# A change to a kernel

A Trainium2 kernel in raw Bass. Each change is traced through the code before it is run; then its result is given, and at the end why.

## The inputs

From the reference program:

~~~python
kernel_name = 'mk_decoder_preln_d1_seqx_r4_6592c0'
~~~

The reference program's inputs, by name, type and shape:

~~~text
x: float32 [32, 100, 256]
ctx_1024: float32 [32, 361, 256]
mask_Bx1x1xS2_if1: int32 [32, 1, 1, 361]
L0_attn_wq: float32 [1024, 256]
L0_attn_wk: float32 [1024, 256]
L0_attn_wv: float32 [1024, 256]
L0_attn_wo: float32 [256, 1024]
L0_xattn_Wq: float32 [256, 256]
L0_xattn_bq: float32 [256]
L0_xattn_Wk: float32 [256, 256]
L0_xattn_bk: float32 [256]
L0_xattn_Wv: float32 [256, 256]
L0_xattn_bv: float32 [256]
L0_xattn_Wo: float32 [256, 256]
L0_xattn_bo: float32 [256]
L0_ffn_centroids: float32 [8, 256]
L0_ffn_w1: float32 [8, 256, 1024]
L0_ffn_b1: float32 [8, 1024]
L0_ffn_w2: float32 [8, 1024, 256]
L0_ffn_b2: float32 [8, 256]
L0_ffn_gamma: float32 [8, 256]
L0_ffn_beta: float32 [8, 256]
~~~

## The kernel

This version passes the check below. Parts that the changes do not touch are left out, as marked.

~~~python
from contextlib import ExitStack
import concourse.bass as bass
from concourse import mybir
F32 = mybir.dt.float32
F32R = mybir.dt.float32r
I32 = mybir.dt.int32
U32 = mybir.dt.uint32
ALU = mybir.AluOpType
ACT = mybir.ActivationFunctionType
AX_X = mybir.AxisListType.X
B, S, D = 32, 100, 256
KD = D // 128
EPS = 1e-5
H1, HD1 = 16, 64
O1 = H1 * HD1
QUAD = 4
QUADS = B // QUAD
QT_TOK = QUAD * S
GH = 4
GB = H1 // GH
GQ = QUAD * GB
ROWS = S * O1 // HD1
NT = O1 // 128
# ... lines 24 to 32 left out
T = 256
# ... lines 34 to 41 left out
def constants(nc, c):
    with nc.semaphore("pool_step") as pool_step, nc.Block() as block:
        @block.gpsimd
        def _(pool):
            pool.memset(c.empty[:, 0:D], 0.0).then_inc(pool_step, 1)
            pool.memset(c.empty[:, D:ROWW], NO_TOKEN).then_inc(pool_step, 1)
            pool.memset(c.ident[:], 0.0).then_inc(pool_step, 1)
# ... lines 49 to 54 left out
            pool.affine_select(out=c.ident[:], in_=c.ident[:], compare_op=ALU.not_equal, fill=1.0, base=0,
                               pattern=[[-1, 128]], channel_multiplier=1).then_inc(pool_step, 1)
            pool.affine_select(out=c.neg_ident[:], in_=c.neg_ident[:], compare_op=ALU.not_equal, fill=-1.0, base=0,
                               pattern=[[-1, 128]], channel_multiplier=1).then_inc(pool_step, 1)
            pool.affine_select(out=c.before[:], in_=c.before[:], compare_op=ALU.is_gt, fill=0.0, base=0,
                               pattern=[[1, S]], channel_multiplier=-1).then_inc(pool_step, 1)
            pool.affine_select(out=c.head_of[:], in_=c.head_of[:], compare_op=ALU.is_ge, fill=0.0, base=0,
                               pattern=[[-HD2, HG]], channel_multiplier=1).then_inc(pool_step, 1)
            pool.wait_ge(pool_step, 12)
            pool.affine_select(out=c.head_of[:], in_=c.head_of[:], compare_op=ALU.is_ge, fill=0.0, base=HD2 - 1,
                               pattern=[[HD2, HG]], channel_multiplier=-1).then_inc(pool_step, 1)
        @block.vector
        def _(dve):
            dve.wait_ge(pool_step, 8)
            dve.tensor_copy(c.ones_r[:], c.ones_f[:])
class Shared:
    pass
def reach(eng, semaphore, value):
    if isinstance(value, int) and value <= 0:
        return
    eng.wait_ge(semaphore, value)
def at_batch(tensor, b, cols):
    if isinstance(b, int):
        return tensor[:, b, cols]
    return tensor[:, bass.ds(b, 1), cols].rearrange("p b d -> p (b d)")
def self_attention(nc, c, x, wqkT, wvT, woT, v_dram, xs):
    with ExitStack() as ctx:
        def sb(name, shape, dt=F32):
            return ctx.enter_context(nc.sbuf_tensor(name, shape, dt))
        def psum(name, shape, dt=F32):
            return ctx.enter_context(nc.psum_tensor(name, shape, dt))
        def sem(name):
            return ctx.enter_context(nc.semaphore(name))
        w_stage = sb("w_stage", [128, 2, KD, O1])
        w_hi = sb("w_hi", [128, 3, KD, O1], F32R)
        w_lo = sb("w_lo", [128, 3, KD, O1], F32R)
        wo_sb = sb("wo_sb", [128, NT, D])
        stats = sb("stats", [S, QUAD, 6])
        mv = sb("mv", [S, QUAD, 2])
        var_eps = sb("var_eps", [S, QUAD])
        rstd = sb("rstd", [S, QUAD])
        xn = sb("xn", [S, QUAD, D])
        x_hi = sb("x_hi", [128, KD, QT_TOK], F32R)
        x_lo = sb("x_lo", [128, KD, QT_TOK], F32R)
        q_t = sb("q_t", [128, 2, ROWS])
        k_t = sb("k_t", [128, 2, ROWS])
        v_tok = sb("v_tok", [S, QUAD, O1])
        v_ext = sb("v_ext", [S, QUAD, H1, HD1 + 1])
# ... lines 103 to 115 stand in the diff
        x_first = sem("x_first")
        x_loaded = sem("x_loaded")
        w_loaded = [sem(f"w_loaded{i}") for i in range(3)]
        w_hi_ready = sem("w_hi_ready")
        w_lo_ready = sem("w_lo_ready")
        wo_loaded = sem("wo_loaded")
        ones_ready = sem("ones_ready")
        stats_ready = sem("stats_ready")
        mv_ready = sem("mv_ready")
        eps_added = sem("eps_added")
        rstd_ready = sem("rstd_ready")
        xn_ready = sem("xn_ready")
        filled = sem("filled")
        drained_act = sem("drained_act")
        drained_dve = sem("drained_dve")
        v_stored = [sem(f"v_stored{i}") for i in range(QUAD)]
        v_loaded = [sem(f"v_loaded{i}") for i in range(QUAD)]
        scores_ready = sem("scores_ready")
        max_ready = sem("max_ready")
        diag_ready = sem("diag_ready")
        shifted_ready = sem("shifted_ready")
        probs_ready = sem("probs_ready")
        pv_ready = sem("pv_ready")
        recip_ready = sem("recip_ready")
        o_ready = sem("o_ready")
        ot_ready = sem("ot_ready")
        ot_copied_act = sem("ot_copied_act")
        ot_copied_dve = sem("ot_copied_dve")
        y_ready = sem("y_ready")
# ... lines 145 to 151 stand in the diff
            for odd in range(2):
                out = dst[64 * odd:64 * odd + 64, :, :].rearrange("p i (s c) -> p i s c", c=H1)[:, :, :, 2 * t + a]
# ... lines 154 to 163 stand in the diff
        block = ctx.enter_context(nc.Block())
        @block.sync
        def _(sp):
            for q in range(QUADS):
                sp.dma_start(c.x[:, QUAD * q:QUAD * (q + 1), 0:D],
                             x[QUAD * q:QUAD * (q + 1)].rearrange("b s d -> s b d")
                             ).then_inc(x_loaded if q else x_first, 16)
            sp.dma_start(wo_sb[:], woT.rearrange("(t p) n -> p t n", p=128)).then_inc(wo_loaded, 16)
            sp.wait_ge(wo_loaded, 16)
            sp.dma_start(xs.rearrange("(k p) d -> p k d", p=128),
                         c.empty[:].unsqueeze(1).to_broadcast([128, SLOTS // 128, ROWW])).then_inc(c.xs_cleared, 16)
            with sp.Fori(0, QUADS) as q:
                for i in range(QUAD):
                    sp.wait_ge(drained_act, q * FILLS + (FX + 2 * i + 2))
                    sp.wait_ge(drained_dve, q * FILLS + (FX + 2 * i + 2))
                    sp.dma_start(v_dram[bass.ds(q * QUAD + i, 1)].rearrange("b s n -> s (b n)"),
                                 v_tok[:, i, :]).then_inc(v_stored[i], 16)
                for i in range(QUAD):
                    sp.wait_ge(v_stored[i], q * 16 + 16)
                    sp.dma_start(v_ext[:, i, :, 0:HD1],
                                 v_dram[bass.ds(q * QUAD + i, 1)].rearrange(
                                     "b s n -> (b s n)").rearrange(
                                     "(h j d) -> j h d", j=S, d=HD1)).then_inc(v_loaded[i], 16)
        @block.scalar
        def _(act):
            for i, (j, w) in enumerate(((2, wvT), (0, wqkT[:, 0:O1]), (1, wqkT[:, O1:2 * O1]))):
                if i >= 2:
                    act.wait_ge(w_lo_ready, i - 1)
                act.dma_start(w_stage[:, i % 2], w.rearrange("(k p) n -> p k n", p=128)).then_inc(w_loaded[i], 16)
                if i == 0:
                    continue
                act.wait_ge(w_loaded[i - 1], 16)
                act.copy(w_hi[:, (i + 1) % 3], w_stage[:, (i - 1) % 2]).then_inc(w_hi_ready, 1)
            act.wait_ge(w_loaded[2], 16)
            act.copy(w_hi[:, 1], w_stage[:, 0]).then_inc(w_hi_ready, 1)
            with act.Fori(0, QUADS) as q:
                for k in range(KD):
                    act.wait_ge(filled, q * FILLS + (k + 1))
                    act.copy(x_hi[:, k], ps_p[k % 2][:, 0:QT_TOK]).then_inc(drained_act, 1)
                for f in range(FX, FV):
                    i, v = (f - FX) // 2, (f - FX) % 2
                    act.wait_ge(filled, q * FILLS + (f + 1))
                    act.copy(v_tok[0:64, i, 512 * v:512 * (v + 1)], ps_p[f % 2][0:64, :]).then_inc(drained_act, 1)
                for f in range(FV, FILLS):
# ... lines 208 to 226 stand in the diff
            pool.memset(v_ext[:, :, :, HD1:HD1 + 1], 1.0).then_inc(ones_ready, 1)
            def inverse_root(q):
                pool.wait_ge(mv_ready, q * QUAD + QUAD)
                pool.sem_inc(pool_passed, 1)
                pool.tensor_scalar(var_eps[:], mv[:, :, 1], EPS, None, ALU.add).then_inc(eps_added, 1)
                pool.wait_ge(eps_added, q + 1)
                pool.tensor_tensor(rstd[:], var_eps[:], c.minus_half[0:S, 0:QUAD], ALU.pow).then_inc(rstd_ready, 1)
            inverse_root(0)
            def quad(q, last):
                for g in range(GQ):
                    pool.wait_ge(max_ready, q * GQ + (g + 1))
                    if g >= 2:
                        pool.wait_ge(shifted_ready, q * GQ + (g - 1))
                    pool.tensor_tensor(diag[:, g % 2],
# ... lines 241 to 247 stand in the diff
            quad(QUADS - 1, True)
        @block.vector
        def _(dve):
            def moments(q):
                for i in range(QUAD):
                    dve.bn_stats(stats[:, i], at_batch(c.x, q * QUAD + i, slice(0, D))).then_inc(stats_ready, 1)
                dve.wait_ge(stats_ready, q * QUAD + QUAD)
                dve.sem_inc(dve_passed, 1)
                for i in range(QUAD):
                    dve.bn_aggr(mv[:, i], stats[:, i]).then_inc(mv_ready, 1)
            def low_bits(i):
                dve.wait_ge(w_hi_ready, i + 1)
                dve.tensor_tensor(w_lo[:, (i + 2) % 3], w_stage[:, i % 2], w_hi[:, (i + 2) % 3].bitcast(F32),
                                  ALU.subtract).then_inc(w_lo_ready, 1)
            dve.wait_ge(x_first, 16)
            moments(0)
            low_bits(0)
            def normalize(q):
                dve.wait_ge(rstd_ready, q + 1)
                for i in range(QUAD):
                    dve.tensor_scalar(xn[:, i], at_batch(c.x, q * QUAD + i, slice(0, D)), mv[:, i, 0:1],
                                      rstd[:, i:i + 1], ALU.subtract, ALU.mult).then_inc(xn_ready, 1)
            normalize(0)
            low_bits(1)
            low_bits(2)
            dve.wait_ge(x_loaded, 16 * (QUADS - 1))
            def quad(q, last):
                for k in range(KD):
                    dve.wait_ge(drained_act, q * FILLS + (k + 1))
                    dve.tensor_tensor(x_lo[:, k], ps_p[k % 2][:, 0:QT_TOK], x_hi[:, k].bitcast(F32),
                                      ALU.subtract).then_inc(drained_dve, 1)
                for f in range(FX, FV):
                    i, v = (f - FX) // 2, (f - FX) % 2
                    dve.wait_ge(filled, q * FILLS + (f + 1))
                    dve.tensor_copy(v_tok[64:S, i, 512 * v:512 * (v + 1)],
                                    ps_p[f % 2][64:S, :]).then_inc(drained_dve, 1)
# ... lines 284 to 322 stand in the diff
            quad(QUADS - 1, True)
        @block.tensor
        def _(pe):
            pe.wait_ge(ones_ready, 1)
            def quad(q):
                pe.wait_ge(xn_ready, q * QUAD + QUAD)
                for k in range(KD):
                    for i in range(QUAD):
                        ins = pe.transpose(ps_p[k % 2][:, S * i:S * (i + 1)], xn[:, i, 128 * k:128 * (k + 1)],
                                           c.ident[0:S, 0:S])
                    ins.then_inc(filled, 1)
                for f in range(FX, FV):
                    i, v = (f - FX) // 2, (f - FX) % 2
                    pe.wait_ge(drained_act, q * FILLS + (f - 1))
                    pe.wait_ge(drained_dve, q * FILLS + (f - 1))
                    if f == FX and isinstance(q, int):
                        pe.wait_ge(w_lo_ready, 1)
                    if f == FX:
                        pe.wait_ge(drained_dve, q * FILLS + KD)
                    for k in range(KD):
                        ins = split3(pe, ps_p[f % 2][0:S, :], x_hi[:, k, S * i:S * (i + 1)],
                                     x_lo[:, k, S * i:S * (i + 1)], w_hi[:, 2, k, 512 * v:512 * (v + 1)],
                                     w_lo[:, 2, k, 512 * v:512 * (v + 1)], k == 0, k == KD - 1)
                    ins.then_inc(filled, 1)
                for f in range(FV, FILLS):
                    t, qk = (f - FV) // 2, (f - FV) % 2
                    if f == FV and isinstance(q, int):
                        pe.wait_ge(w_lo_ready, 3)
                        pe.wait_ge(wo_loaded, 16)
                    pe.wait_ge(drained_act, q * FILLS + (f - 1))
                    pe.wait_ge(drained_dve, q * FILLS + (f - 1))
                    for k in range(KD):
                        ins = split3(pe, ps_p[f % 2][:, 0:QT_TOK], w_hi[:, qk, k, 128 * t:128 * (t + 1)],
                                     w_lo[:, qk, k, 128 * t:128 * (t + 1)], x_hi[:, k], x_lo[:, k],
                                     k == 0, k == KD - 1)
                    ins.then_inc(filled, 1)
# ... lines 359 to 421 stand in the diff
                quad(q)
def paired(eng, emit):
    emit(0, 0, False)
    emit(1, 1, False)
    with eng.Fori(1, B // 2 - 1) as i:
        emit(i * 2, 0, False)
        emit(i * 2 + 1, 1, False)
    emit(B - 2, 0, False)
    emit(B - 1, 1, True)
def row(b):
    return b if isinstance(b, int) else bass.ds(b, 1)
def cross_attention(nc, c, ctx_in, mask, maskT, wq, wk, wv, wo, bq, bk, bv, bo):
    with ExitStack() as ctx:
        def sb(name, shape, dt=F32):
            return ctx.enter_context(nc.sbuf_tensor(name, shape, dt))
        def psum(name, shape, dt=F32):
            return ctx.enter_context(nc.psum_tensor(name, shape, dt))
        def sem(name):
            return ctx.enter_context(nc.semaphore(name))
        KP = KT[0]
        wq_sb = sb("wq2", [128, KD, D])
        wk_st = sb("wk_stage", [128, KD, D])
        wv_st = sb("wv_stage", [128, KD, D])
        wk_hi = sb("wk_hi", [128, KD, D], F32R)
        wk_lo = sb("wk_lo", [128, KD, D], F32R)
        wv_hi = sb("wv_hi", [128, KD, D], F32R)
        wv_lo = sb("wv_lo", [128, KD, D], F32R)
        wo_sb = sb("wo2", [128, KD, D])
        bq_sb = sb("bq", [128, KD])
        bk_sb = sb("bk", [128, KD])
        bv_sb = sb("bv", [KP, D])
        bo_sb = sb("bo", [S, D])
        mask_t = sb("mask_t", [KP, 3, B], I32)
        key_live = sb("key_live", [KP, 3, B])
        key_bias = sb("key_bias", [KP, 3, B])
        mask_i = sb("mask_i", [S, 2, S2], I32)
        mask_f = sb("mask_f", [S, 2, S2])
# ... lines 459 to 474 left out
        v_ext = sb("v_ext2", [KP, 2, 3, H2, 32])
        masked = sb("masked", [S, 2, S2])
        row_max = sb("row_max2", [S, 2, 4])
        diag = sb("diag2", [S, 2, 4, S], F32R)
        probs = sb("probs2", [KP, 2, 3, 4 * S])
        recip = sb("recip2", [S, H2])
        o_raw = sb("o_raw", [128, 4 * S])
        o_norm = sb("o_norm2", [S, D])
        o_t = sb("o_t2", [128, KD * S])
        ps_p = [psum(f"psb_p{i}", [128, 512]) for i in range(2)]
        ps_s = [psum(f"psb_s{i}", [128, 512]) for i in range(2)]
        ps_t = [psum(f"psb_t{i}", [128, 512]) for i in range(2)]
        ps_o = psum("psb_o", [128, 512])
        ps_f = psum("psb_f", [128, 512])
# ... lines 489 to 514 left out
        scores_ready = sem("scores2_ready")
        max_ready = sem("max2_ready")
        diag_ready = sem("diag2_ready")
        shifted_ready = sem("shifted2_ready")
        probs_ready = sem("probs2_ready")
        pv_ready = sem("pv2_ready")
        raw_copied = sem("raw_copied")
        raw_turned = sem("raw_turned")
        recip_ready = sem("recip2_ready")
        o_ready = sem("o2_ready")
        ot_ready = sem("ot2_ready")
        ot_copied = sem("ot2_copied")
        y_ready = sem("y2_ready")
# ... lines 528 to 532 left out
        def bank(pp, f):
            return ps_p[(FILLS * pp + f) % 2]
# ... lines 535 to 542 left out
        def _(sp):
            for dst, src in ((wk_st, wk), (wv_st, wv), (wq_sb, wq), (wo_sb, wo)):
                sp.dma_start(dst[:], src.rearrange("(k p) n -> p k n", p=128)).then_inc(w_loaded, 16)
            sp.dma_start(bq_sb[:], bq).then_inc(w_loaded, 16)
            sp.dma_start(bk_sb[:], bk).then_inc(w_loaded, 16)
            sp.dma_start(bv_sb[:], bv.rearrange("(o n) -> o n", o=1).to_broadcast([KP, D])).then_inc(w_loaded, 16)
            sp.dma_start(bo_sb[:], bo.rearrange("(o n) -> o n", o=1).to_broadcast([S, D])).then_inc(w_loaded, 16)
# ... lines 550 to 552 left out
            def load(pb, p, _):
# ... lines 554 to 564 left out
                sp.dma_start(mask_i[:, p, :], m.to_broadcast([S, S2])).then_inc(mask_loaded[p], 16)
            paired(sp, load)
        @block.gpsimd
        def _(pool):
# ... lines 569 to 571 left out
            pool.memset(v_ext[:, :, :, :, HD2:32], 0.0).then_inc(pad_ready, 1)
# ... lines 573 to 579 left out
            def ln_step(pb):
                pool.wait_ge(mv_ready, pb + 1)
                pool.sem_inc(pool_passed, 1)
                pool.tensor_scalar(var_eps[:], mv[:, 1:2], EPS, None, ALU.add).then_inc(eps_added, 1)
                pool.wait_ge(eps_added, pb + 1)
                pool.tensor_tensor(rstd[:], var_eps[:], c.minus_half[0:S, 0:1], ALU.pow).then_inc(rstd_ready, 1)
            def mask_step(pb, pp):
# ... lines 587 to 591 left out
                pool.tensor_copy(v_ext[:, pp, :, :, HD2:HD2 + 1].rearrange("p k h o -> p k (h o)"),
                                 live.to_broadcast([KP, 3, H2])).then_inc(ones_ready, 1)
            def bo_step(pb):
                pool.wait_ge(xn_ready, pb + 1)
                xb = at_batch(c.x, pb, slice(0, D))
                pool.tensor_tensor(xb, xb, bo_sb[:], ALU.add).then_inc(bo_added, 1)
            def place(pb, pp, g):
                pool.wait_ge(q_split, 2 * pb + 2)
                for src, dst in ((q_hi, qd_hi), (q_lo, qd_lo)):
                    pool.tensor_tensor(dst[:, pp, g], src[:, S * g:S * (g + 1)].unsqueeze(1).to_broadcast([128, HG, S]),
                                       c.head_of[:].unsqueeze(2).to_broadcast([128, HG, S]),
                                       ALU.mult).then_inc(qd_ready, 1)
            def diagonal(b, u):
                pool.wait_ge(max_ready, b * H2 + 4 * (u + 1))
                reach(pool, shifted_ready, b * 12 + 3 * (u - 1))
                pool.tensor_tensor(diag[:, u % 2], c.neg_ident[0:S, 0:S].unsqueeze(1).to_broadcast([S, 4, S]),
                                   row_max[:, u % 2].unsqueeze(2).to_broadcast([S, 4, S]),
# ... lines 609 to 631 left out
        def _(act):
# ... lines 633 to 655 left out
            def exps(b, u, kt):
                if kt == 0:
                    reach(act, pv_ready, b * 4 + (u - 1))
                i = 3 * u + kt
                act.wait_ge(shifted_ready, b * 12 + (i + 1))
                act.sem_inc(act_passed, 1)
                bias = key_bias[0:KT[kt], kt, b:b + 1] if isinstance(b, int) else key_bias[0:KT[kt], kt, bass.ds(b, 1)]
                act.activation(probs[0:KT[kt], u % 2, kt], ps_t[i % 2][0:KT[kt], 0:4 * S], ACT.Exp,
                               bias=bias, scale=HD2 ** -0.5).then_inc(probs_ready, 1)
            def raw_out(b):
                act.wait_ge(pv_ready, b * 4 + 4)
                act.copy(o_raw[:], ps_o[:, 0:4 * S]).then_inc(raw_copied, 1)
            def turned_out(b):
                act.wait_ge(ot_ready, b + 1)
                act.copy(o_t[:], ps_f[:, 0:KD * S]).then_inc(ot_copied, 1)
# ... lines 671 to 701 left out
        def _(dve):
            for j, (hi, lo, st) in enumerate(((wk_hi, wk_lo, wk_st), (wv_hi, wv_lo, wv_st))):
                dve.wait_ge(w_hi_ready, j + 1)
                dve.tensor_tensor(lo[:], st[:], hi[:].bitcast(F32), ALU.subtract).then_inc(w_lo_ready, 1)
            def norm_stats(pb):
                dve.bn_stats(stats[:], at_batch(c.x, pb, slice(0, D))).then_inc(stats_ready, 1)
# ... lines 708 to 710 left out
            def normalize(pb):
                dve.wait_ge(rstd_ready, pb + 1)
                dve.tensor_scalar(xn[:], at_batch(c.x, pb, slice(0, D)), mv[:, 0:1], rstd[:], ALU.subtract,
# ... lines 714 to 725 left out
            def keys(pb, pp):
                for g in range(KD):
                    dve.wait_ge(drained_act, pb * NA + ACT_OF[K0 + g])
                    dve.scalar_tensor_tensor(out=k_lo[:, pp, g], in0=bank(pp, K0 + g)[:, 0:S2E],
                                             scalar=bk_sb[:, g:g + 1], in1=k_hi[:, pp, g].bitcast(F32),
                                             op0=ALU.add, op1=ALU.subtract).then_inc(drained_dve, 1)
            def values(pb, pp):
                for kt in range(3):
                    dve.wait_ge(filled, pb * FILLS + (V0 + kt + 1))
                    n = KT[kt]
                    dve.tensor_tensor(v_ext[0:n, pp, kt, :, 0:HD2],
                                      bank(pp, V0 + kt)[0:n, 0:D].rearrange("p (h d) -> p h d", h=H2),
                                      bv_sb[0:n, :].rearrange("p (h d) -> p h d", h=H2),
                                      ALU.add).then_inc(drained_dve, 1)
            def maximum(b, p, h):
# ... lines 741 to 744 left out
                dve.wait_ge(scores_ready, b * H2 + (h + 1))
                dve.sem_inc(dve_passed, 1)
                dve.tensor_tensor_reduce(masked[:, h % 2], ps_s[h % 2][0:S, 0:S2], mask_f[:, p], 1.0, -3.0e38,
                                         ALU.add, ALU.max,
                                         row_max[:, (h // 4) % 2, h % 4:h % 4 + 1]).then_inc(max_ready, 1)
# ... lines 750 to 752 left out
            def quotients(b):
                o = ps_f[0:S, 0:H2 * 32].rearrange("p (h d) -> p h d", h=H2)
                dve.wait_ge(raw_turned, b + 1)
                dve.reciprocal(recip[:], o[:, :, HD2]).then_inc(recip_ready, 1)
                dve.wait_ge(recip_ready, b + 1)
                dve.tensor_tensor(o_norm[:].rearrange("p (h d) -> p h d", h=H2), o[:, :, 0:HD2],
                                  recip[:].unsqueeze(2).to_broadcast([S, H2, HD2]), ALU.mult).then_inc(o_ready, 1)
            def residual(b):
                dve.wait_ge(y_ready, b + 1)
                dve.wait_ge(bo_added, b + 1)
                xb = at_batch(c.x, b, slice(0, D))
                dve.tensor_tensor(xb, ps_f[0:S, 0:D], xb, ALU.add).then_inc(x2_ready, 1)
# ... lines 765 to 799 left out
        def _(pe):
# ... lines 801 to 804 left out
            def context(pb, pp):
                reach(pe, ctx_loaded[pp], (pb - pp) * 16 + 32)
                for k in range(KD):
                    bank_free(pe, pb, C0 + k)
                    for kt in range(3):
                        ins = pe.transpose(bank(pp, k)[:, KT0[kt]:KT0[kt] + KT[kt]],
                                           c_tok[0:KT[kt], pp, kt, 128 * k:128 * (k + 1)],
                                           c.ident[0:KT[kt], 0:KT[kt]])
                    ins.then_inc(filled, 1)
            def turn_x(pb, pp):
                bank_free(pe, pb, XT)
                pe.wait_ge(xn_ready, pb + 1)
                for k in range(KD):
                    ins = pe.transpose(bank(pp, XT)[:, S * k:S * (k + 1)], xn[:, 128 * k:128 * (k + 1)],
                                       c.ident[0:S, 0:S])
# ... lines 820 to 828 left out
            def keys(pb, pp):
                pe.wait_ge(drained_dve, pb * ND + DVE_OF[1])
                for g in range(KD):
                    bank_free(pe, pb, K0 + g)
                    for k in range(KD):
                        cols = slice(128 * g, 128 * (g + 1))
# ... lines 835 to 837 left out
            def values(pb, pp):
                for kt in range(3):
                    bank_free(pe, pb, V0 + kt)
                    rows = slice(KT0[kt], KT0[kt] + KT[kt])
# ... lines 842 to 845 left out
            def scores(b, p, h):
# ... lines 847 to 850 left out
                reach(pe, max_ready, b * H2 + (h - 1))
                pe.matmul(ps_s[h % 2][0:S, 0:S2E], qd_hi[:, p, h // HG, h % HG, :], k_hi[:, p, h // HG],
                          start=True, stop=True).then_inc(scores_ready, 1)
            def shifted(b, p, u, kt):
                if u == 0 and kt == 0:
                    pe.wait_ge(drained_dve, b * ND + DVE_OF[K0 + 1])
                g, heads = u // 2, slice(4 * (u % 2), 4 * (u % 2) + 4)
                i, n = 3 * u + kt, KT[kt]
                reach(pe, probs_ready, b * 12 + (i - 1))
                rows = slice(KT0[kt], KT0[kt] + n)
                out = ps_t[i % 2][0:n, 0:4 * S]
                split3(pe, out, k_hi[:, p, g, rows], k_lo[:, p, g, rows],
                       qd_hi[:, p, g, heads].rearrange("p h s -> p (h s)"),
                       qd_lo[:, p, g, heads].rearrange("p h s -> p (h s)"), True, False)
                if kt == 0:
                    pe.wait_ge(diag_ready, b * 4 + (u + 1))
                pe.matmul(out, c.ones_r[0:S, 0:n], diag[:, u % 2].rearrange("p h s -> p (h s)"),
                          start=False, stop=True).then_inc(shifted_ready, 1)
            def weighted(b, p, u):
# ... lines 870 to 873 left out
                for kt in range(3):
                    pe.wait_ge(probs_ready, b * 12 + (3 * u + kt + 1))
                    n = KT[kt]
                    for h in range(4):
                        ins = pe.matmul(ps_o[32 * h:32 * (h + 1), S * u:S * (u + 1)], v_ext[0:n, p, kt, 4 * u + h, :],
                                        probs[0:n, u % 2, kt, S * h:S * (h + 1)], start=(kt == 0), stop=(kt == 2))
                ins.then_inc(pv_ready, 1)
            def turn_raw(b):
                pe.wait_ge(raw_copied, b + 1)
                reach(pe, x2_ready, b)
                for u in range(4):
                    ins = pe.transpose(ps_f[0:S, 128 * u:128 * (u + 1)], o_raw[:, S * u:S * (u + 1)], c.ident[:])
                ins.then_inc(raw_turned, 1)
            def turn_out(b):
                pe.wait_ge(o_ready, b + 1)
                for k in range(KD):
                    ins = pe.transpose(ps_f[:, S * k:S * (k + 1)], o_norm[:, 128 * k:128 * (k + 1)],
                                       c.ident[0:S, 0:S])
                ins.then_inc(ot_ready, 1)
            def project(b):
                pe.wait_ge(ot_copied, b + 1)
                for k in range(KD):
                    ins = pe.matmul(ps_f[0:S, 0:D], o_t[:, S * k:S * (k + 1)], wo_sb[:, k, :],
                                    start=(k == 0), stop=(k == KD - 1))
                ins.then_inc(y_ready, 1)
# ... lines 899 to 960 left out
def route(nc, c, centT, xs):
    with ExitStack() as ctx:
        def sb(name, shape, dt=F32):
            return ctx.enter_context(nc.sbuf_tensor(name, shape, dt))
        def psum(name, shape, dt=F32):
            return ctx.enter_context(nc.psum_tensor(name, shape, dt))
# ... lines 967 to 995 left out
        ps_x = [psum(f"psc_x{i}", [128, 512]) for i in range(4)]
        ps_a = [psum(f"psc_a{i}", [128, 512]) for i in range(2)]
        ps_b = psum("psc_b", [128, 512])
        ps_n = psum("psc_n", [128, 512])
# ... lines 1000 to 1020 left out
        def _(pool):
            pool.iota(c.x[:, :, D:ROWW].rearrange("s b o -> s (b o)"), pattern=[[S, B]], base=0, channel_multiplier=1,
                      allow_small_or_imprecise_dtypes=True).then_inc(tables_ready, 1)
            pool.iota(first_w[:], pattern=[[-1, E]], base=E, channel_multiplier=0,
# ... lines 1025 to 1027 left out
            pool.iota(steps[:], pattern=[[T, MAXT]], base=0, channel_multiplier=0,
                      allow_small_or_imprecise_dtypes=True).then_inc(tables_ready, 1)
            pool.iota(tile_no[:], pattern=[[1, TILES + 1]], base=0, channel_multiplier=0,
                      allow_small_or_imprecise_dtypes=True).then_inc(tables_ready, 1)
            pool.wait_ge(mv_ready, B)
            pool.tensor_scalar(var_eps[:], mv[:, :, 1], EPS, None, ALU.add).then_inc(eps_added, 1)
# ... lines 1034 to 1052 left out
        def _(pe):
            def turn(q):
# ... lines 1055 to 1057 left out
                for k in range(KD):
                    for i in range(QUAD):
                        ins = pe.transpose(ps_x[2 * (q % 2) + k][:, S * i:S * (i + 1)],
                                           feats[:, q % 2, i, 128 * k:128 * (k + 1)], c.ident[0:S, 0:S])
# ... lines 1062 to 1082 left out
        def _(dve):
# ... lines 1084 to 1109 left out
            def over_e(t):
                return t.unsqueeze(2).to_broadcast([S, B, E])
            def over_b(t):
                return t.unsqueeze(1).to_broadcast([S, B, E])
# ... lines 1114 to 1118 left out
            link(dve.tensor_tensor(best[:], best[:], over_b(nan_w[:]), ALU.add))
# ... lines 1120 to 1123 left out
            src, step, k = totals, 1, 0
            while step < B:
                dst = scan[k % 2]
                dve.tensor_copy(dst[:, 0:step], src[:, 0:step])
                link(dve.tensor_tensor(dst[:, step:B], src[:, step:B], src[:, 0:B - step], ALU.add))
                src, step, k = dst, 2 * step, k + 1
            link(dve.tensor_tensor(more[:], src[:, B - 1].unsqueeze(2).to_broadcast([S, E, MAXT]),
                                   steps[:].unsqueeze(1).to_broadcast([S, E, MAXT]), ALU.is_gt))
            link(dve.tensor_reduce(n_tiles[:], more[:], AX_X, ALU.add))
            end, step, j = n_tiles, 1, 0
            while step < E:
                dst = ends[j % 2]
                dve.tensor_copy(dst[:, 0:step], end[:, 0:step])
                link(dve.tensor_tensor(dst[:, step:E], end[:, step:E], end[:, 0:E - step], ALU.add))
# ... lines 1138 to 1140 left out
            link(dve.tensor_tensor(pos[:], src[:], totals[:], ALU.subtract))
            link(dve.tensor_tensor(pos[:], ps_b[0:S, 0:B * E].rearrange("p (b e) -> p b e", e=E), pos[:], ALU.add))
            link(dve.tensor_tensor(pos[:], pos[:], over_b(start[:]), ALU.add))
            link(dve.tensor_tensor(pos[:], pos[:], onehot[:], ALU.mult))
            link(dve.tensor_reduce(slot_f[:], pos[:], AX_X, ALU.add))
            dve.tensor_copy(slot[:], slot_f[:]).then_inc(slot_ready, 1)
            link(dve.tensor_tensor(past[:], end[0:1].unsqueeze(1).to_broadcast([1, TILES + 1, E]),
                                   tile_no[:].unsqueeze(2).to_broadcast([1, TILES + 1, E]), ALU.is_le))
            link(dve.tensor_reduce(expert_f[:], past[:], AX_X, ALU.add))
            link(dve.tensor_scalar(expert_f[:], expert_f[:], float(E - 1), None, ALU.min))
            dve.tensor_copy(c.tile_expert[:], expert_f[:])
def experts(nc, c, xs, w1, w2, gamma, beta, b1, b2, centroids, out):
    with ExitStack() as ctx:
        def sb(name, shape, dt=F32):
            return ctx.enter_context(nc.sbuf_tensor(name, shape, dt))
        def psum(name, shape, dt=F32):
            return ctx.enter_context(nc.psum_tensor(name, shape, dt))
# ... lines 1158 to 1184 left out
        ps_x = psum("psd_x", [128, KD * T])
        ps_h = [psum(f"psd_h{i}", [128, 512]) for i in range(4)]
        ps_y = [psum(f"psd_y{i}", [128, 512]) for i in range(NH)]
# ... lines 1188 to 1211 left out
        y_ready = sem("y4_ready")
# ... lines 1213 to 1227 left out
        def _(sp):
            def load_rows(j, p):
                reach(sp, xf_ready, j - 1)
                reach(sp, token_ready, j - 1)
                src = xs[j * T:(j + 1) * T, :] if isinstance(j, int) else xs[bass.ds(j * T, T), :]
                sp.dma_start(rows[:, p], src.rearrange("(t r) d -> r t d", r=128)).then_inc(rows_loaded[p], 16)
# ... lines 1234 to 1237 left out
            sp.dma_start(cen[:], centroids.rearrange("(o e) d -> o e d", o=1).to_broadcast([128, E, D])
                         ).then_inc(tables, 16)
            sp.dma_start(b2_sb[:], b2.rearrange("(o e) d -> o e d", o=1).to_broadcast([128, E, D])
# ... lines 1241 to 1252 left out
        def _(pool):
            def inverse_root(n):
                pool.wait_ge(mv_ready, n * NH + NH)
                pool.sem_inc(pool_passed, 1)
                pool.tensor_scalar(var_eps[:], mv[:, :, 1], EPS, None, ALU.add).then_inc(eps_added, 1)
                pool.wait_ge(eps_added, n + 1)
                pool.tensor_tensor(rstd[:], var_eps[:], c.minus_half[:, 0:NH], ALU.pow).then_inc(rstd_ready, 1)
            def prepare(j, p):
# ... lines 1261 to 1263 left out
                pool.tensor_tensor(xf[:, p], rows[:, p, :, 0:D], feats[:], ALU.add).then_inc(xf_ready, 1)
# ... lines 1265 to 1308 left out
        def _(dve):
            dve.wait_ge(tables, 16 * 5)
            def moments(n, src):
                for t in range(NH):
                    dve.bn_stats(stats[:, t], src[:, t, 0:D]).then_inc(stats_ready, 1)
# ... lines 1314 to 1317 left out
            def normalize(n, dst, src, ready):
                dve.wait_ge(rstd_ready, n + 1)
                for t in range(NH):
                    ins = dve.tensor_scalar(dst[:, t], src[:, t, 0:D], mv[:, t, 0:1], rstd[:, t:t + 1], ALU.subtract,
# ... lines 1322 to 1335 left out
            def weigh(j, p):
                e = expert_of(dve, j)
                reach(dve, ez_ready, j)
                dve.tensor_tensor(prod[:], feats[:], cen[:, bass.ds(e, 1), :].to_broadcast([128, NH, D]),
                                  ALU.mult).then_inc(prod_ready, 1)
                dve.wait_ge(prod_ready, j + 1)
                dve.tensor_reduce(z[:], prod[:], AX_X, ALU.add).then_inc(z_ready, 1)
# ... lines 1343 to 1347 left out
                dve.tensor_scalar(ez[:], ez[:], 1.0, None, ALU.add).then_inc(alpha_step, 1)
                dve.wait_ge(alpha_step, 2 * j + 1)
                dve.reciprocal(alpha[:, p], ez[:]).then_inc(alpha_step, 1)
# ... lines 1351 to 1354 left out
            def step(j, p, last):
# ... lines 1356 to 1358 left out
                for f in range(1, NF, 2):
# ... lines 1360 to 1362 left out
                    dve.tensor_scalar(hid[:, f], ps_h[f % 4][:, 0:T], b1_sb[:, f, bass.ds(e, 1)], 0.0, ALU.add,
# ... lines 1364 to 1374 left out
                for t in range(NH):
                    dve.wait_ge(y_filled, NH * j + (t + 1))
                    dve.tensor_tensor(y[:, t], ps_y[t][:, 0:D], b2_sb[:, bass.ds(e, 1), :].rearrange(
                        "p o d -> p (o d)"), ALU.add).then_inc(y_ready, 1)
                for t in range(NH):
                    dve.wait_ge(y_ready, NH * j + (t + 1))
                    dve.scalar_tensor_tensor(out=res[:, p, t], in0=y[:, t], scalar=alpha[:, p, t:t + 1],
                                             in1=xf[:, p, t], op0=ALU.mult, op1=ALU.add).then_inc(res_ready, 1)
            over_tiles(dve, step)
        @block.tensor
        def _(pe):
            def turn(j, p):
                pe.wait_ge(xhat_ready, j + 1)
                reach(pe, h_in_ready, j)
                for k in range(KD):
                    for t in range(NH):
                        ins = pe.transpose(ps_x[:, T * k + 128 * t:T * k + 128 * (t + 1)],
                                           xhat[:, t, 128 * k:128 * (k + 1)], c.ident[:])
                ins.then_inc(turned, 1)
            turn(0, 0)
            def step(j, p, last):
# ... lines 1396 to 1407 left out
                reach(pe, y_ready, NH * j)
# ... lines 1409 to 1414 left out
def build(nc, ins, out):
    c = Shared()
    with ExitStack() as ctx:
        def sb(name, shape, dt=F32):
            return ctx.enter_context(nc.sbuf_tensor(name, shape, dt))
        c.x = sb("x_all", [S, B, ROWW])
        c.ident = sb("ident", [128, 128])
        c.neg_ident = sb("neg_ident", [128, 128])
        c.ones_f = sb("ones_f", [128, 128])
        c.ones_r = sb("ones_r", [128, 128], F32R)
        c.before = sb("before", [S, S])
# ... lines 1426 to 1428 left out
        xs = nc.dram_tensor("routed_rows", (SLOTS, ROWW), F32, kind="Internal").ap()
# ... lines 1430 to 1471 left out
    arrays, ins = {}, {}
# ... lines 1473 to 1475 left out
        ins[name] = nc.dram_tensor(f"in_{name}", v.shape, _mybir.dt.from_np(v.dtype), kind="ExternalInput").ap()
# ... lines 1477 to 1480 left out
~~~

## The check

Each version is built for the chip and then run in the instruction-level simulator with its race detector on. The run must end, and the outputs must be finite and agree with the reference within bounds. A version can fail by a data race, a semaphore race, a deadlock, NaN or inf, wrong values, a read of memory that it has not written, or a refusal by the build. The simulator fills memory that was never written with NaN and refuses most reads of bytes that still belong to an earlier tile.

## Change 1, to the kernel above

~~~diff
--- before.py
+++ after.py
@@ -103,13 +103,13 @@
         row_max = sb("row_max", [S, 2, GH])
         diag = sb("diag", [S, 2, GH, S], F32R)
         probs = sb("probs", [S, 2, GH * S])
-        recip = sb("recip", [S, GH])
+        recip = sb("recip", [S, 2, GH])
         o_norm = sb("o_norm", [S, 2, GH * HD1])
         o_t = sb("o_t", [128, 2, ROWS // 2])
         ps_p = [psum(f"ps_p{i}", [128, 512]) for i in range(2)]
         ps_s = [psum(f"ps_s{i}", [128, 512]) for i in range(2)]
         ps_t = [psum(f"ps_t{i}", [128, 512]) for i in range(2)]
-        ps_o = psum("ps_o", [128, 512])
+        ps_o = [psum("ps_o", [128, 512]), ps_p[1]]
         ps_ot = psum("ps_ot", [128, 512])
         dve_passed = sem("dve_passed_a")
         pool_passed = sem("pool_passed_a")
@@ -145,7 +145,16 @@
         x1_ready = sem("x1_ready")
         FX, FV = KD, KD + 2 * QUAD
         FILLS = FV + 2 * NT
-        TAIL = 4
+        ROUNDS = GQ // 2
+        TAIL = 3
+        def batch_of(g):
+            return 2 * (g // (2 * GB)) + g % 2
+        def quarter_of(g):
+            return g % (2 * GB) // 2
+        def in_round(r):
+            return (2 * r, 2 * r + 1) if 0 <= r < ROUNDS else ()
+        def last_round_of_pair(r):
+            return 0 <= r < ROUNDS and r % GB == GB - 1
         def spread(copy, f, a):
             t, dst = (f - FV) // 2, (q_t if (f - FV) % 2 == 0 else k_t)
             src = ps_p[f % 2][64 * a:64 * a + 64, 0:QT_TOK].rearrange("p (i s) -> p i s", s=S)
@@ -154,10 +163,10 @@
                 ins = copy(out, src[:, odd::2, :])
             return ins
         def copy_ot(copy, g, a):
-            src = ps_ot[64 * a:64 * a + 64, 0:2 * S].rearrange("p (w k two) -> p w k two", w=2, two=2)
+            src = ps_ot[64 * a:64 * a + 64, 2 * S * (g % 2):2 * S * (g % 2 + 1)].rearrange("p (w k two) -> p w k two", w=2, two=2)
             for odd in range(2):
-                base = (g % GB) * GH * S // 2
-                out = o_t[64 * odd:64 * odd + 64, (g // GB) % 2, base:base + GH * S // 2].rearrange(
+                base = quarter_of(g) * GH * S // 2
+                out = o_t[64 * odd:64 * odd + 64, g % 2, base:base + GH * S // 2].rearrange(
                     "p (w a k) -> p w a k", w=2, a=2)[:, :, a, :]
                 ins = copy(out, src[:, :, :, odd])
             return ins
@@ -208,19 +217,17 @@
                     act.wait_ge(filled, q * FILLS + (f + 1))
                     ins = spread(act.copy, f, 0)
                     ins.then_inc(drained_act, 1)
-                for j in range(GQ + TAIL):
-                    if 0 <= j - 1 < GQ:
-                        g = j - 1
+                for r in range(ROUNDS + TAIL):
+                    for g in in_round(r - 1):
                         act.wait_ge(shifted_ready, q * GQ + (g + 1))
                         if g >= 2:
                             act.wait_ge(pv_ready, q * GQ + (g - 1))
                         act.activation(probs[:, g % 2], ps_t[g % 2][0:S, 0:GH * S], ACT.Exp,
                                        scale=HD1 ** -0.5).then_inc(probs_ready, 1)
-                    if 0 <= j - 3 < GQ:
-                        g = j - 3
-                        act.wait_ge(ot_ready, q * GQ + (g + 1))
-                        if g >= 2 * GB and g % GB == 0:
-                            act.wait_ge(y_ready, q * QUAD + (g // GB - 1))
+                    for g in in_round(r - 2):
+                        act.wait_ge(ot_ready, q * GQ + (g - g % 2 + 2))
+                        if g == 2 * GB:
+                            act.wait_ge(y_ready, q * QUAD + 2)
                         copy_ot(act.copy, g, 0).then_inc(ot_copied_act, 1)
         @block.gpsimd
         def _(pool):
@@ -241,7 +248,7 @@
                                        c.neg_ident[0:S, 0:S].unsqueeze(1).to_broadcast([S, GH, S]),
                                        row_max[:, g % 2].unsqueeze(2).to_broadcast([S, GH, S]),
                                        ALU.mult).then_inc(diag_ready, 1)
-                    if g == 6 and not last:
+                    if g == 7 and not last:
                         inverse_root(q + 1)
             with pool.Fori(0, QUADS - 1) as q:
                 quad(q, False)
@@ -284,39 +291,38 @@
                 for f in range(FV, FILLS):
                     dve.wait_ge(filled, q * FILLS + (f + 1))
                     spread(dve.tensor_copy, f, 1).then_inc(drained_dve, 1)
-                for j in range(GQ + TAIL):
-                    if j < GQ:
-                        g = j
+                for r in range(ROUNDS + TAIL):
+                    for g in in_round(r):
                         dve.wait_ge(scores_ready, q * GQ + (g + 1))
                         if g >= 2:
                             dve.wait_ge(diag_ready, q * GQ + (g - 1))
                         dve.reduce_max(row_max[:, g % 2], ps_s[g % 2][0:S, 0:GH * S].rearrange(
                             "p (h j) -> p h j", h=GH), AX_X).then_inc(max_ready, 1)
-                    if 0 <= j - 2 < GQ:
-                        g = j - 2
+                    for g in in_round(r - 2):
                         dve.wait_ge(pv_ready, q * GQ + (g + 1))
-                        o = ps_o[0:S, 0:GH * (HD1 + 1)].rearrange("p (h d) -> p h d", h=GH)
-                        dve.reciprocal(recip[:], o[:, :, HD1]).then_inc(recip_ready, 1)
+                        o = ps_o[g % 2][0:S, 0:GH * (HD1 + 1)].rearrange("p (h d) -> p h d", h=GH)
+                        dve.reciprocal(recip[:, g % 2], o[:, :, HD1]).then_inc(recip_ready, 1)
                         dve.wait_ge(recip_ready, q * GQ + (g + 1))
                         if g >= 2:
                             dve.wait_ge(ot_ready, q * GQ + (g - 1))
                         dve.tensor_tensor(o_norm[:, g % 2].rearrange("p (h d) -> p h d", h=GH), o[:, :, 0:HD1],
-                                          recip[:].unsqueeze(2).to_broadcast([S, GH, HD1]),
+                                          recip[:, g % 2].unsqueeze(2).to_broadcast([S, GH, HD1]),
                                           ALU.mult).then_inc(o_ready, 1)
-                    if 0 <= j - 3 < GQ:
-                        g = j - 3
-                        dve.wait_ge(ot_ready, q * GQ + (g + 1))
-                        if g >= 2 * GB and g % GB == 0:
-                            dve.wait_ge(y_ready, q * QUAD + (g // GB - 1))
+                    for g in in_round(r - 3):
+                        if last_round_of_pair(r - 3):
+                            i = batch_of(g)
+                            dve.wait_ge(y_ready, q * QUAD + (i - i % 2 + 2))
+                            xb = at_batch(c.x, q * QUAD + i, slice(0, D))
+                            dve.tensor_tensor(xb, ps_p[0][0:S, D * (i % 2):D * (i % 2 + 1)], xb,
+                                              ALU.add).then_inc(x1_ready, 1)
+                    for g in in_round(r - 2):
+                        dve.wait_ge(ot_ready, q * GQ + (g - g % 2 + 2))
+                        if g == 2 * GB:
+                            dve.wait_ge(y_ready, q * QUAD + 2)
                         copy_ot(dve.tensor_copy, g, 1).then_inc(ot_copied_dve, 1)
-                    if 0 <= j - 4 < GQ and (j - 4) % GB == GB - 1:
-                        i = (j - 4) // GB
-                        dve.wait_ge(y_ready, q * QUAD + (i + 1))
-                        xb = at_batch(c.x, q * QUAD + i, slice(0, D))
-                        dve.tensor_tensor(xb, ps_p[i % 2][0:S, 0:D], xb, ALU.add).then_inc(x1_ready, 1)
-                    if j == 6 and not last:
+                    if r == 3 and not last:
                         moments(q + 1)
-                    if j == 9 and not last:
+                    if r == 5 and not last:
                         normalize(q + 1)
             with dve.Fori(0, QUADS - 1) as q:
                 quad(q, False)
@@ -359,63 +365,64 @@
                 pe.wait_ge(drained_act, q * FILLS + FILLS)
                 pe.wait_ge(drained_dve, q * FILLS + FILLS)
                 def head(src, g, h):
-                    i, lo = g // GB, 64 * ((g // GB) % 2)
-                    r = ((g % GB) * GH + h) * S
+                    i = batch_of(g)
+                    lo, r = 64 * (i % 2), (quarter_of(g) * GH + h) * S
                     return src[lo:lo + 64, i // 2, r:r + S]
-                for j in range(GQ + TAIL):
-                    if j < GQ:
-                        g = j
-                        if g >= 2:
-                            pe.wait_ge(max_ready, q * GQ + (g - 1))
-                        for h in range(GH):
+                for r in range(ROUNDS + TAIL):
+                    pair = in_round(r)
+                    if pair and r >= 1:
+                        pe.wait_ge(max_ready, q * GQ + 2 * r)
+                    for h in range(GH):
+                        for g in pair:
                             ins = pe.matmul(ps_s[g % 2][0:S, S * h:S * (h + 1)], head(q_t, g, h), head(k_t, g, h),
                                             start=True, stop=True)
-                        ins.then_inc(scores_ready, 1)
-                    if 0 <= j - 1 < GQ:
-                        g = j - 1
+                            if h == GH - 1:
+                                ins.then_inc(scores_ready, 1)
+                    for g in in_round(r - 2):
+                        i = batch_of(g)
+                        if quarter_of(g) == 0:
+                            pe.wait_ge(v_loaded[i], q * 16 + 16)
+                        pe.wait_ge(probs_ready, q * GQ + (g + 1))
                         if g >= 2:
-                            pe.wait_ge(probs_ready, q * GQ + (g - 1))
+                            pe.wait_ge(o_ready, q * GQ + (g - 1))
                         for h in range(GH):
+                            ins = pe.matmul(ps_o[g % 2][0:S, (HD1 + 1) * h:(HD1 + 1) * (h + 1)],
+                                            probs[:, g % 2, S * h:S * (h + 1)],
+                                            v_ext[:, i, quarter_of(g) * GH + h, :], start=True, stop=True)
+                        ins.then_inc(pv_ready, 1)
+                    pair = in_round(r - 1)
+                    if pair and r >= 2:
+                        pe.wait_ge(probs_ready, q * GQ + 2 * (r - 1))
+                    for h in range(GH):
+                        for g in pair:
                             pe.matmul(ps_t[g % 2][0:S, S * h:S * (h + 1)], head(k_t, g, h), head(q_t, g, h),
                                       start=(h == 0), stop=False, skip_group_check=True)
+                    for g in pair:
                         pe.wait_ge(diag_ready, q * GQ + (g + 1))
-                        ins = pe.matmul(ps_t[g % 2][0:S, 0:GH * S], c.ones_r[0:S, 0:S],
-                                        diag[:, g % 2].rearrange("p h j -> p (h j)"), start=False, stop=True,
-                                        skip_group_check=True)
-                        ins.then_inc(shifted_ready, 1)
-                    if 0 <= j - 2 < GQ:
-                        g = j - 2
-                        if g % GB == 0:
-                            pe.wait_ge(v_loaded[g // GB], q * 16 + 16)
-                        pe.wait_ge(probs_ready, q * GQ + (g + 1))
-                        if g >= 1:
-                            pe.wait_ge(o_ready, q * GQ + g)
-                        for h in range(GH):
-                            ins = pe.matmul(ps_o[0:S, (HD1 + 1) * h:(HD1 + 1) * (h + 1)],
-                                            probs[:, g % 2, S * h:S * (h + 1)],
-                                            v_ext[:, g // GB, (g % GB) * GH + h, :], start=True, stop=True)
-                        ins.then_inc(pv_ready, 1)
-                    if 0 <= j - 3 < GQ:
-                        g = j - 3
+                        pe.matmul(ps_t[g % 2][0:S, 0:GH * S], c.ones_r[0:S, 0:S],
+                                  diag[:, g % 2].rearrange("p h j -> p (h j)"), start=False, stop=True,
+                                  skip_group_check=True).then_inc(shifted_ready, 1)
+                    for g in in_round(r - 3):
+                        if last_round_of_pair(r - 3):
+                            i = batch_of(g)
+                            pe.wait_ge(ot_copied_act, q * GQ + (2 * (r - 3) + 2))
+                            pe.wait_ge(ot_copied_dve, q * GQ + (2 * (r - 3) + 2))
+                            if i >= 2:
+                                pe.wait_ge(x1_ready, q * QUAD + 2)
+                            heads = o_t[:, i % 2, :].rearrange("p (s t) -> p t s", t=NT)
+                            for t in range(NT):
+                                ins = pe.matmul(ps_p[0][0:S, D * (i % 2):D * (i % 2 + 1)], heads[:, t, :],
+                                                wo_sb[:, t, :], start=(t == 0), stop=(t == NT - 1))
+                            ins.then_inc(y_ready, 1)
+                    for g in in_round(r - 2):
                         pe.wait_ge(o_ready, q * GQ + (g + 1))
-                        if g >= 1:
-                            pe.wait_ge(ot_copied_act, q * GQ + g)
-                            pe.wait_ge(ot_copied_dve, q * GQ + g)
+                        if g >= 2:
+                            pe.wait_ge(ot_copied_act, q * GQ + (g - g % 2))
+                            pe.wait_ge(ot_copied_dve, q * GQ + (g - g % 2))
                         for w in range(2):
-                            ins = pe.transpose(ps_ot[:, S * w:S * (w + 1)], o_norm[:, g % 2, 128 * w:128 * (w + 1)],
-                                               c.ident[0:S, 0:S])
+                            ins = pe.transpose(ps_ot[:, 2 * S * (g % 2) + S * w:2 * S * (g % 2) + S * (w + 1)],
+                                               o_norm[:, g % 2, 128 * w:128 * (w + 1)], c.ident[0:S, 0:S])
                         ins.then_inc(ot_ready, 1)
-                    if 0 <= j - 4 < GQ and (j - 4) % GB == GB - 1:
-                        i = (j - 4) // GB
-                        pe.wait_ge(ot_copied_act, q * GQ + (j - 3))
-                        pe.wait_ge(ot_copied_dve, q * GQ + (j - 3))
-                        if i >= 2:
-                            pe.wait_ge(x1_ready, q * QUAD + (i - 1))
-                        heads = o_t[:, i % 2, :].rearrange("p (s t) -> p t s", t=NT)
-                        for t in range(NT):
-                            ins = pe.matmul(ps_p[i % 2][0:S, 0:D], heads[:, t, :], wo_sb[:, t, :],
-                                            start=(t == 0), stop=(t == NT - 1))
-                        ins.then_inc(y_ready, 1)
                 pe.wait_ge(x1_ready, q * QUAD + QUAD)
             quad(0)
             with pe.Fori(1, QUADS) as q:
~~~

### Trace

**1. Hunks.** Constants: GB=4, GQ=16, ROUNDS=8, TAIL=3, so r runs 0..10. FILLS=26.
- H1: `recip` becomes [S,2,GH]. `ps_o` becomes a pair, and `ps_o[1]` is the bank `ps_p[1]`.
- H2: helpers. Round r holds g=2r and 2r+1. `batch_of`: g 0..7 alternate batches 0,1; g 8..15 alternate 2,3. `quarter_of`=g%8//2.
- H3: `copy_ot` reads `ps_ot` columns 200·(g%2) onward and writes `o_t[:, g%2]`.
- H4: ACT runs exp for round r-1 and `copy_ot` for round r-2.
- H5: Pool runs `inverse_root` at g==7.
- H6: DVE order is max(r), recip/o_norm(r-2), residual(r-3) from `ps_p[0]` halves, copy(r-2), moments at r=3, normalize at r=5.
- H7: PE order is scores(r), pv(r-2), shifted(r-1), projection(r-3), transposes(r-2).

**2. Indices.** For g=5: batch 1, quarter 2, `lo`=64, `i//2`=0, `o_t` slot 1, base 400. For g=14: batch 2, quarter 3, `lo`=0, `i//2`=1, slot 0, base 600, ending at 800=ROWS//2. The slot g%2 equals i%2, which the projection reads. `ps_ot` uses columns 0..399 and `ps_p[0]` uses 0..255 and 256..511. All indices are in range, and every quarter of each batch is written once.

**3. Interleaved scores and shifted matmuls.** Even g reads partitions 0..63 and odd g reads 64..127, so they are different row tiles. The Trainium skill's "PSUM — Partial Sum Buffer" forbids two row tiles in one bank at once. Here they go to `ps_s[0]`/`ps_s[1]` and `ps_t[0]`/`ps_t[1]`, and each bank always keeps its own row tile. `start=(h == 0)` clears bits only in its own bank. Heads 1..3 overwrite clear columns and the `ones_r` matmul adds onto columns 0..399.
- Reuse of `ps_s`: `max_ready ≥ 2r` covers g=2r-2 and 2r-1.
- Reuse of `ps_t`: `probs_ready ≥ 2(r-1)` covers round r-2's exps.
- `scores_ready` counts g+1 in order, since matmuls complete in program order ("TensorE: Matmul & The Clock Gate").

**4. `ps_o[1]` = `ps_p[1]`: does it clash with the fills?** The first pv write (g=1, r=2) follows `drained_act`/`drained_dve ≥ q*FILLS+FILLS`. The next quad's transpose k=1 writes the bank after `pe.wait_ge(o_ready, q*GQ+16)` for g=15, which fires after the last DVE read of it. The projection now uses only `ps_p[0]`. The alias is closed on both sides.

**5. pv, probs, recip, o_norm.**
- pv(g) waits `o_ready ≥ g-1`, meaning o_norm(g-2), the last reader of the same `ps_o` bank, has completed.
- exp(g) waits `pv_ready ≥ g-1` before reusing `probs[:, g%2]`.
- `recip[:, g%2]` was last read by o_norm(g-2). The chain o_norm(g-2) → `o_ready` → pv(g) → `pv_ready ≥ g+1` → reciprocal(g) orders it by semaphores.
- `o_norm[:, g%2]` waits `ot_ready ≥ g-1`.
- `v_loaded[i]` is waited at g=0,1,8,9, for batches 0,1,2,3.

**6. `ps_ot` holds both groups in one bank: can PE write while a copy reads?** Copies for g=2m and 2m+1 wait `ot_ready ≥ 2m+2`, so both transposes are done. The transposes for pair m+1 wait both `ot_copied ≥ 2m+2`, so all four copies are done. ACT reads partitions 0..63 and DVE 64..127, which are different quadrants. Across quads g=0,1 have no wait, but the projection at r=10 waited `ot_copied ≥ 16` on both engines. No overlap remains.

**7. `ps_p[0]` projection and residual.** `last_round_of_pair` holds for rounds 3 and 7, so r=6 and r=10.
- r=6: PE waits `ot_copied ≥ 8`, then writes i=0 and i=1. Group 0 has finished accumulating before group 1's `start` clears the bank's bits, and the clear leaves data intact.
- DVE waits `y_ready ≥ q*4+2` for both residuals, so it reads only after both groups.
- r=10: PE waits `x1_ready ≥ q*4+2` and DVE waits `y_ready ≥ q*4+4`.
- The next quad's write follows `x1_ready ≥ q*4+4`.
- Each residual has one PSUM input.

**8. `o_t` overwrite.** g=8 and g=9 overwrite slots 0 and 1, copied at r=6. The wait `y_ready ≥ q*4+2` at `g == 2*GB` sits before both on each queue. PE gives y=2 at r=6, before the transposes of g=8,9. Across quads, copy(g=0) follows `ot_ready`, which fires after the earlier projection matmuls on PE.

**9. Deadlock test, round r.**
- PE scores(r) needs max(r-1), first in DVE's r-1, which needs only scores(r-1) and diag(r-2).
- pv(r-2) needs exp(r-2), issued at ACT's r-1 after shifted(r-2) from PE's r-1. ACT's preceding copy(r-4) needs transposes from PE's r-2. It also needs o_norm(r-3), from DVE's r-1.
- shifted(r-1) needs diag(r-1), which needs max(r-1) and shifted(r-2), both earlier.
- transposes(r-2) need o_norm(r-2) from DVE's r. That sits after max(r), fed by PE's scores(r), and needs pv(r-2), both issued earlier in PE's r.
- They also need copy(r-3): ACT issues it at r-1 after exp(r-2), and DVE at r-1.
- ACT's exp(r-1) at r needs shifted(r-1) and pv(r-2), both in PE's r ahead of the transposes.
- r=6: the projection needs copies of round 3, issued at r=5. DVE's residual waits on y=2, and PE reaches it without needing DVE's later steps of r=6.
- r=10: the projection needs copies of round 7 from r=9 and x1=2 from r=6.

Every wait points backward or to an earlier point of the same round, so no cycle forms.

**10. Layer norm prefetch.** Pool stops after diag(7) at `mv_ready ≥ (q+1)*4+4`. diag(7) needs max(7) from DVE's r=3. DVE's r=3 then runs o_norm(round 1), copy(round 1) and moments. Those need PE's r=3, whose shifted(round 2) needs diag(4), diag(5), issued before the stop. diag(7) needs `shifted_ready ≥ 6`, also from PE's r=3. So moments runs and Pool goes on to diag(8). normalize at r=5 finds `rstd_ready ≥ q+2`. It overwrites `xn` long after this quad's transposes, which are ordered through `filled` and the scores waits. It touches batches of quad q+1, while the residual touches quad q.

**11. Counts per quad.** scores, max, diag, shifted, probs, pv, recip, o, ot and both `ot_copied` semaphores gain 16 each. y and x1 gain 4. Each has a single incrementing engine. PSUM stays at eight banks and `recip` grows 16 bytes per partition.

**12. Weighing.** No fault was found in indices, accumulation bits, bank sharing or wait order. The riskiest new access is the DVE read of `ps_p[0]` halves beside PE's second projection group. It is closed by `dve.wait_ge(y_ready, q * QUAD + (i - i % 2 + 2))`, and its reverse is closed by `pe.wait_ge(x1_ready, q * QUAD + 2)`. The version should pass.

Verdict before the run: it passes the check (chance of passing: 88 in 100).

### Result

The version passed the check.

## Why change 1 passed

A near version failed with a data race:

~~~text
PsumBankConflict: PSUM bank conflict (core 0): DVE READ(ps_ot) and the earlier PE WRITE(ps_ot) both use PSUM bank 7, partitions 64-95, and nothing orders them: the earlier instruction is PE instruction #208 and engine DVE is only synchronized with PE instructions through #206.
Prior Instruction I-1578 :  PE Matmult out=[dt.float32@ps_ot_set+300:[[512, 128], [1, 100]]] in=[dt.float32@ident_set:[[128, 100], [1, 100]], dt.float32@o_norm_set+384:[[512, 100], [1, 128]]] start_tensor_calc=True stop_tensor_calc=True is_transpose=True tile_size=(128, 128) tile_position=(0, 0)  update:S[ot_ready]++1
[cut]
~~~

From that version to this one:

~~~diff
--- before.py
+++ after.py
@@ -226,5 +226,5 @@
                                        scale=HD1 ** -0.5).then_inc(probs_ready, 1)
                     for g in in_round(r - 2):
-                        act.wait_ge(ot_ready, q * GQ + (g + 1))
+                        act.wait_ge(ot_ready, q * GQ + (g - g % 2 + 2))
                         if g == 2 * GB:
                             act.wait_ge(y_ready, q * QUAD + 2)
@@ -312,10 +312,10 @@
                         if last_round_of_pair(r - 3):
                             i = batch_of(g)
-                            dve.wait_ge(y_ready, q * QUAD + (i + 1))
+                            dve.wait_ge(y_ready, q * QUAD + (i - i % 2 + 2))
                             xb = at_batch(c.x, q * QUAD + i, slice(0, D))
                             dve.tensor_tensor(xb, ps_p[0][0:S, D * (i % 2):D * (i % 2 + 1)], xb,
                                               ALU.add).then_inc(x1_ready, 1)
                     for g in in_round(r - 2):
-                        dve.wait_ge(ot_ready, q * GQ + (g + 1))
+                        dve.wait_ge(ot_ready, q * GQ + (g - g % 2 + 2))
                         if g == 2 * GB:
                             dve.wait_ge(y_ready, q * QUAD + 2)
@@ -409,5 +409,5 @@
                             pe.wait_ge(ot_copied_dve, q * GQ + (2 * (r - 3) + 2))
                             if i >= 2:
-                                pe.wait_ge(x1_ready, q * QUAD + (i - 1))
+                                pe.wait_ge(x1_ready, q * QUAD + 2)
                             heads = o_t[:, i % 2, :].rearrange("p (s t) -> p t s", t=NT)
                             for t in range(NT):
@@ -418,6 +418,6 @@
                         pe.wait_ge(o_ready, q * GQ + (g + 1))
                         if g >= 2:
-                            pe.wait_ge(ot_copied_act, q * GQ + (g - 1))
-                            pe.wait_ge(ot_copied_dve, q * GQ + (g - 1))
+                            pe.wait_ge(ot_copied_act, q * GQ + (g - g % 2))
+                            pe.wait_ge(ot_copied_dve, q * GQ + (g - g % 2))
                         for w in range(2):
                             ins = pe.transpose(ps_ot[:, 2 * S * (g % 2) + S * w:2 * S * (g % 2) + S * (w + 1)],
~~~

The change puts two groups into one PSUM bank: `ps_ot` holds even g in columns 0..199 and odd g in 200..399. The rule comes from the Trainium skill, "PSUM — Partial Sum Buffer": two engines in the same bank and quadrant collide even at different columns, so waits must guard the bank.

The near version waited `ot_ready ≥ q * GQ + (g + 1)`. For even g, `copy_ot` could then read while PE still wrote the odd group. The message names the write: I-1578, a transpose at `ps_ot_set+300` from `o_norm_set+384`. That is odd g with w=1: column 200+100, source 256+128. It is PE instruction #208 and DVE is synchronized through #206, two transposes earlier. The DVE read is the copy of the even group: `copy_ot` is DVE's only read of `ps_ot`, and the odd group's copy waits for the `ot_ready` increment of #208 itself.

The passing line `dve.wait_ge(ot_ready, q * GQ + (g - g % 2 + 2))` holds both copies until both groups are written, and ACT has the same wait. In the other direction, `ot_copied_act` and `ot_copied_dve ≥ q * GQ + (g - g % 2)` hold the next pair's transposes until all four copies finish. A failure from the older form of those waits, from ACT's, or from the older `y_ready` and `x1_ready` waits is not shown: the near version had them too, and the message reports only the DVE read.

Before the change one group filled the bank at a time, so `g + 1` was enough. The pass settles nothing about the chip.

The trace in hindsight. One clause is too wide: step 3 says each bank always keeps its own row tile, which holds for the head matmuls only, since the `ones_r` matmul reads partitions 0..99 and writes both `ps_t` banks, as it did before the change. Step 6 decided it: it asked whether PE can write `ps_ot` while a copy reads, and closed it with `ot_ready ≥ 2m+2` and `ot_copied ≥ 2m+2`, the waits the near version lacked. Step 12 ranked `ps_p[0]` as riskiest, but the near run failed on `ps_ot`. Step 2 computes `lo`; that it matches the data rests on `spread`, printed across the kernel and the diff. Step 3's accumulate onto `ps_t` uses `skip_group_check=True` and was argued from the bit rules. The result settles steps 9 and 10 (no deadlock) and step 4 (the `ps_o[1]` alias) for the simulator.

To carry over. When a change packs two groups into different columns of one PSUM bank, check that each reader is ordered against every PE write of both groups in the same bank and quadrant: after the PE writes before it, and before the next PE write.
